# A change to a kernel

A Trainium2 kernel in raw Bass. Each change is traced through the code before it is run; then its result is given, and at the end why.

## The inputs

From the reference program:

~~~python
kernel_name = 'mk_xattn_ffn_d1_seqx_r8_f8f17d'
~~~

The reference program's inputs, by name, type and shape:

~~~text
x: float32 [2, 256, 256]
ctx_512: float32 [2, 512, 64]
L0_xattn_Wq: float32 [2048, 256]
L0_xattn_w_kc_q: float32 [16, 128, 192]
L0_xattn_w_kc_kv: float32 [16, 128, 64]
L0_xattn_W_qr: float32 [16, 192, 64]
L0_xattn_W_kr: float32 [16, 64, 64]
L0_xattn_Wo: float32 [256, 2048]
L0_ffn_gate_weight: float32 [32, 256]
L0_ffn_e_score_correction_bias: float32 [32]
L0_ffn_w1: float32 [32, 128, 256]
L0_ffn_w3: float32 [32, 128, 256]
L0_ffn_w2: float32 [32, 256, 128]
L0_ffn_ws1: float32 [128, 256]
L0_ffn_ws3: float32 [128, 256]
L0_ffn_ws2: float32 [256, 128]
~~~

## The kernel

This version passes the check below. Parts that the changes do not touch are left out, as marked.

~~~python
from contextlib import ExitStack
import numpy as np
import concourse.bass as bass
from concourse import mybir
ALU = mybir.AluOpType
ACT = mybir.ActivationFunctionType
AX = mybir.AxisListType
F32 = mybir.dt.float32
F32R = mybir.dt.float32r
U32 = mybir.dt.uint32
BF16 = mybir.dt.bfloat16
F16 = mybir.dt.float16
P = 128
B, S, D = 2, 256, 256
L, DC = 512, 64
H, K, R, CQ = 16, 128, 64, 192
T = B * S
TT = T // P
ND = D // P
LC = L // P
HALF = CQ // 2
E, G, GE, TOPG, TOPK, I = 32, 4, 8, 2, 4, 128
# ... lines 23 to 31 left out
WM = HG * (D + CQ)
WG = NPG * NQT * P + NPG * P
WN = HG * (DC + D)
WGRP = WM + WG + WN
TILES = H * B * (S // P)
TPG = TILES // NG
WE = 2 * ND * I + D
NX = E + 1
BLK = 64
NU = E
DIR = 12
NG_U = NU - DIR
XG, XS, YS, GS = 4, 4, 4, 4
NK = TT * TOPK
C_LT, C_ONE, C_IOTA, C_PAD, C_VAL, C_TS, C_TI, C_END = 0, P, P + E, P + E + BLK, P + 2 * E + BLK, P + 2 * E + BLK + NK, \
    P + 3 * E + BLK + NK, P + 4 * E + BLK + NK
C_OV, C_END = C_END, C_END + E
C_ST, C_EX, C_DG, C_END = C_END, C_END + E, C_END + 2 * E, C_END + 3 * E
CODE_TAKEN, CODE_EXPERT, CODE_OWN = 1 << 20, 8192, 4096
LOWEST, KILLED, GONE = -3.0e38, -3.1e38, 3.0e38
# ... lines 52 to 58 stand in the diff
def build(nc, x, ctx_kv, w_attn, w_gate, gate_bias, w_exp, rope_q, rope_kv, ident_in, iota_in, w_sh, moe_c, iota_t, xn_dram, y_dram, out):
    with ExitStack() as stack:
        def sb(name, shape, dt=F32):
            return stack.enter_context(nc.sbuf_tensor(name, shape, dt))
        def sem(name):
            return stack.enter_context(nc.semaphore(name))
        x_sb = sb("x_sb", [P, TT, D])
        xn = sb("xn", [P, TT, D])
        xnT = sb("xnT", [P, 2, ND, T], F32R)
        nmat = sb("nmat", [P, NP, D])
        rope = sb("rope", [P, NQT, 2, S])
        rtmp = sb("rtmp", [P, 4, T])
        kdup = sb("kdup", [P, 2, B * L], F32R)
        prob = sb("prob", [P, 3, L])
        pT = sb("pT", [P, PR, LC, S])
        ctmp = sb("ctmp", [P, 2, S])
        ctT = sb("ctT", [P, NP, T])
        kv = sb("kv", [P, B * LC, DC])
        kvr = sb("kvr", [P, B * LC, 2, DC])
        kvb = sb("kvb", [P, B * LC, 3, DC], BF16)
        kvtab = sb("kvtab", [P, LC, 2, DC])
# ... lines 80 to 83 left out
        stat = sb("stat", [P, 2 * TT, 6])
        mv = sb("mv", [P, 2 * TT, 2])
        std = sb("std", [P, 2 * TT, 1])
        rstd = sb("rstd", [P, 2 * TT, 1])
# ... lines 88 to 109 stand in the diff
        pickr = sb("pickr", [P, NK], U32)
        key = sb("key", [P, 2, NK], U32)
        own = sb("own", [P, NK], U32)
        topw = sb("topw", [P, 2, TT, TOPK])
        over = sb("over", [P, 3, E])
        found = sb("found", [P, E])
        idx = sb("idx", [P, NU], U32)
        eo = sb("eo", [P, E], U32)
        place = sb("place", [P, NK], U32)
        placef = sb("placef", [P, 3, NK])
        wsum = sb("wsum", [P, TT, 3])
        wslot = sb("wslot", [P, DIR])
        tokf = sb("tokf", [P, DIR])
        shift = sb("shift", [P, TT, 1])
        empty = sb("empty", [BLK, 2 * NU])
# ... lines 125 to 134 left out
        gmat = sb_early("gmat", [P, NPG, NQT, P])
        early.close()
        wall = sb("wall", [P, E * WE])
        bank = [stack.enter_context(nc.psum_tensor(f"bank{i}", [P, 512], F32)) for i in range(8)]
        work = bank[0:2]
        s_ps = (bank[2], bank[3], bank[4], bank[6])
# ... lines 141 to 156 left out
        inv_ps = bank[7][0:BLK, 0:2 * NU]
# ... lines 158 to 160 left out
        acc_ps = (bank[4], bank[7])
        sw_ps = bank[7][0:BLK, D:D + 2 * DIR]
# ... lines 163 to 165 left out
        def wq(g, i, dc):
            a = half_of(g) + i * (D + CQ) + dc * P
            return wring[:, a:a + P]
        def wkcq(g, i):
            a = half_of(g) + i * (D + CQ) + D
# ... lines 171 to 180 left out
        def woT(g, i):
            a = half_of(g) + WM + WG + HG * DC + i * D
            return wring[:, a:a + D]
# ... lines 184 to 189 left out
        lgT = masked[:, :, :].rearrange("p t e -> p (t e)")
        eq_v = prob[:, 0, :]
        sh_s, sh_g = prob[:, 1, :], prob[:, 2, :]
# ... lines 193 to 206 left out
        one_hot = kdup[:, :, :].rearrange("p a t -> p (a t)").rearrange("p (r i t) -> p r i t", r=2, i=2)
        yd = xnT[:, :, :, :].rearrange("p a d t -> p (a d t)").rearrange("p (r i a d) -> p r i a d", r=2, i=2, a=2)
        tokens = rt_flat[:, 2 * T:3 * T]
        w_both = ct_flat[:, 6 * T:6 * T + 2 * NK * DIR].rearrange("p (s i e) -> p s i e", s=2, e=DIR)
        y4 = ctT[:, :, :].rearrange("p n t -> p (n t)").rearrange("p (t k d) -> p t k d", t=TT, k=TOPK)
        iota_both = moe[:, C_OV:C_EX].rearrange("p (s e) -> p s e", s=2)
        iota_ex, diag_e = moe[:, C_EX:C_DG], moe[0:E, C_DG:C_END]
        lower, ones_e, iota_b = moe[:, C_LT:C_ONE], moe[:, C_ONE:C_IOTA], moe[:, C_IOTA:C_PAD]
# ... lines 215 to 221 stand in the diff
        wide = xn[:, 2:4, :].rearrange("p t (s m) -> p t s m", s=2)
        def f(ap):
            return ap.bitcast(F32)
        d_x = sem("d_x"); d_kv = sem("d_kv"); d_const = sem("d_const"); d_rope = sem("d_rope"); d_gate = sem("d_gate")
        d_wm = [[sem(f"d_wm{i}_{j}") for j in range(HG)] for i in range(2)]
        d_wg = [sem(f"d_wg{i}") for i in range(2)]
        d_wn = [sem(f"d_wn{i}") for i in range(2)]
        d_ws = sem("d_ws")
        d_sh = sem("d_sh"); d_moe = sem("d_moe"); d_xn = [sem(f"d_xn{i}") for i in range(TT)]
        d_xg = [sem(f"d_xg{i}") for i in range(XG)]; d_yu = [sem(f"d_yu{i}") for i in range(YS // 2)]
        d_y4 = [sem(f"d_y4{i}") for i in range(TT * TOPK)]
        d_out = sem("d_out")
        chain_v = sem("chain_v")
        chain_p = sem("chain_p")
        ln_std = sem("ln_std"); ln_mv = sem("ln_mv"); ln_xn = sem("ln_xn")
        kv_roped = sem("kv_roped")
        xT_mm = sem("xT_mm"); xT_hi = sem("xT_hi"); xT_lo = sem("xT_lo")
        kT_mm = sem("kT_mm"); kT_hi = sem("kT_hi"); kT_lo = sem("kT_lo")
        wk_full = sem("wk_full"); wk_out = sem("wk_out"); m_lo = sem("m_lo")
        rope_a = sem("rope_a"); rope_p = sem("rope_p")
        q_lo = sem("q_lo")
        s_mm = sem("s_mm"); s_max = sem("s_max"); s_exp = sem("s_exp"); s_inv = sem("s_inv")
        p_hi = sem("p_hi"); p_lo = sem("p_lo"); d_pT = [sem(f"d_pT{i}") for i in range(PR)]; kv_parts = sem("kv_parts")
        t_mm = sem("t_mm"); t_out = sem("t_out"); t_outv = sem("t_outv")
        r_mm = sem("r_mm"); s_wide = sem("s_wide"); pv_mm = sem("pv_mm"); c_half = sem("c_half"); c_sum = sem("c_sum")
        o_mm = sem("o_mm"); x1_done = sem("x1_done"); x1_stat = sem("x1_stat"); x2_std = sem("x2_std"); x2_mv = sem("x2_mv"); x2_n = sem("x2_n")
        y_mm = sem("y_mm"); y_fa = sem("y_fa"); n_mm = sem("n_mm"); n_ev = sem("n_ev"); rs_done = sem("rs_done"); lg_n = sem("lg_n")
        gs_mm = sem("gs_mm"); gate_c = sem("gate_c")
        lgT_mm = sem("lgT_mm"); lgT_ev = sem("lgT_ev"); lg_mm = sem("lg_mm"); lg_sc = sem("lg_sc")
        sh1_mm = sem("sh1_mm"); sh3_mm = sem("sh3_mm"); sh_silu = sem("sh_silu"); sh_gated = sem("sh_gated")
        sh_mm = sem("sh_mm"); sh_sum = sem("sh_sum")
        em_done = sem("em_done"); const_b = sem("const_b"); hot_done = sem("hot_done"); cnt_mm = sem("cnt_mm"); rank_mm = sem("rank_mm"); ov_done = sem("ov_done")
        base_mm = sem("base_mm"); cmp_done = sem("cmp_done"); eo_mm = sem("eo_mm"); eo_done = sem("eo_done")
        one_done = sem("one_done"); r_done = sem("r_done")
        inv_mm = sem("inv_mm"); idx_done = sem("idx_done")
        placed = sem("placed")
        xt_mm = sem("xt_mm"); xt_ev = sem("xt_ev"); hu_mm = sem("hu_mm"); su_done = sem("su_done"); gu_done = sem("gu_done")
# ... lines 259 to 265 stand in the diff
            {0: "-N1", 3: "M0 M1", 6: "A0 B0 M2", 7: "G0 M3 C0", 9: "z0 A1 B1", 10: "R0 R1 R2", 11: "C1", 12: "G1", 14: "P0 P1", 15: "P2 N0"},
# ... lines 267 to 272 stand in the diff
                yield (g, s[1], int(s[2])) if s[0] == "-" else (g + 1, s[0], int(s[1]))
        PROLOGUE = [(0, s[0], int(s[1])) for s in "W6 M0 W2 X0 M1 W3 A0 B0 x0 G0 C0 M2 W5 z0 M3 R0 K0 R1 R2 A1 B1 C1 G1".split()]
        SEQ = PROLOGUE + [s for t in range(TILES) for s in steps(t)]
# ... lines 276 to 284 left out
        def await_out(eng, hb):
            eng.wait_ge((t_out, t_outv)[hb % 2], hb // 2 + 1)
# ... lines 287 to 294 left out
        def rope_tile(eng, link, g, j, k, scratch):
# ... lines 296 to 301 left out
            eng.tensor_tensor(t0.rearrange("p (b s) -> p b s", b=B), own.rearrange("p (b s) -> p b s", b=B), cos, ALU.mult)
            link(eng.tensor_tensor(t1.rearrange("p (b s) -> p b s", b=B), other.rearrange("p (b s) -> p b s", b=B), sin,
                                   ALU.mult))
            return eng.tensor_tensor(roped[:, j, k, :], t0, t1, ALU.add)
# ... lines 306 to 315 left out
        def _(sp):
            sp.dma_start(x_sb[:, :, :], x).then_inc(d_x, 16)
            def load_group(g, part):
                if part[0] == "m":
                    a, n, s = int(part[1]) * (D + CQ), D + CQ, d_wm[g % 2][int(part[1])]
                else:
                    a, n, s = {"g": (WM, WG, d_wg[g % 2]), "n": (WM + WG, WN, d_wn[g % 2])}[part]
                sp.dma_start(wring[:, half_of(g) + a:half_of(g) + a + n], w_attn[g, :, a:a + n]).then_inc(s, 16)
            load_group(0, "m0")
            sp.dma_start(ident[:, :], ident_in).then_inc(d_const, 16)
            for i in range(1, HG):
                load_group(0, f"m{i}")
            sp.dma_start(kv[:, :, :], ctx_kv).then_inc(d_kv, 16)
            sp.dma_start(kvtab[:, :, :, :], rope_kv).then_inc(d_kv, 16)
            sp.dma_start(rope[:, :, :, :], rope_q).then_inc(d_rope, 16)
# ... lines 331 to 334 left out
            sp.dma_start(gateT[:, :, :], w_gate).then_inc(d_gate, 16)
            sp.dma_start(bias[:, :], gate_bias).then_inc(d_gate, 16)
            sp.dma_start(iota[:, :], iota_in).then_inc(d_gate, 16)
            sp.wait_ge(kv_roped, 1)
            sp.dma_start(moe[:, 0:C_END], moe_c).then_inc(d_moe, 16)
            def load_expert(e):
                sp.dma_start(wall[:, e * WE:(e + 1) * WE], w_exp[e]).then_inc(d_ws, 16)
            def turn(t):
                hb = t // 2
# ... lines 344 to 350 stand in the diff
            loads.update({21 + 2 * i: [(3, part)] for i, part in enumerate(("m0", "m1", "m2", "m3", "g", "n"))})
            room = {35: 1, 37: 2, 39: 3, 41: 4, 43: 5, 51: 8, 53: 12, 55: 16, 57: 20, 59: 24, 61: 28}
            held = 0
            for t in range(1, TILES, 2):
                turn(t)
                for g, part in loads.get(t, ()):
                    sp.wait_ge(wk_full, N_DONE[g - 2])
                    load_group(g, part)
                while held < room.get(t, 0):
                    n = [(held + 1) * WE <= end for end in regions].index(True)
                    if n == 0:
                        sp.wait_ge(wk_full, N_DONE[NG - 2])
                    elif n == 1:
                        sp.wait_ge(wk_full, N_DONE[NG - 1])
                    elif n == 2:
                        sp.wait_ge(wk_full, max(*Q_DONE[NG - 1], N_DONE[NG - 1]))
                    elif n == 3:
                        await_ropes(sp)
                    else:
                        sp.wait_ge(q_lo, NP)
                    load_expert(held)
                    held += 1
            sp.wait_ge(q_lo, NP)
            sp.dma_start(w_shared, w_sh).then_inc(d_sh, 16)
            sp.wait_ge(s_mm, TILES)
            sp.dma_start(tokens, iota_t).then_inc(d_iota, 16)
# ... lines 377 to 379 left out
            for tt in range(TT):
                sp.wait_ge(x2_n, tt + 1)
                sp.dma_start(xn_dram[tt * P:(tt + 1) * P, :], xn[:, tt, :]).then_inc(d_xn[tt], 16)
            for j in range(NG_U // 2):
                sp.wait_ge(yu_ev, j + 1)
                r = 2 * j % YS
                sp.dma_start(y_dram[2 * j * P:(2 * j + 2) * P, :].rearrange("(r p) d -> p r d", r=2), yu[:, r:r + 2, :]) \
                  .then_inc(d_yu[j % (YS // 2)], 16)
            for tt in range(TT):
                sp.wait_ge(fin, tt + 1)
                sp.dma_start(out[tt * P:(tt + 1) * P, :], x_sb[:, tt, :]).then_inc(d_out, 16)
            sp.wait_ge(d_out, 16 * TT)
        @block.tensor
        def _(pe):
# ... lines 394 to 397 left out
            def fill(n):
                for _ in range(n):
                    pe.matmul(pv_ps[:, 0:S], prob[:, 0, 0:P], prob[:, 0, 0:S], start=True, stop=True)
            def bank_free(u):
                if u >= 2:
# ... lines 403 to 405 left out
                    elif kind in "RP":
# ... lines 407 to 411 left out
            def step(g, kind, i):
# ... lines 413 to 441 left out
                elif kind in "RP":
# ... lines 443 to 451 left out
                    else:
                        pe.matmul(work[u % 2][:, :], gmat[:, j, i, :], roped[:, j, i, :],
                                  start=False, stop=True, skip_group_check=True).then_inc(wk_full, 1)
# ... lines 455 to 469 left out
                elif kind == "O":
# ... lines 471 to 473 left out
                    for tt in range(TT):
                        mm = pe.matmul(o_ps[tt // 2][:, (tt % 2) * D:(tt % 2 + 1) * D], ctT[:, i, tt * P:(tt + 1) * P],
                                       nmat[:, i, :], start=(i == 0 and tt % 2 == 0), stop=(i == NP - 1 and tt % 2 == 1),
                                       skip_group_check=True)
                        if i == NP - 1 and tt % 2 == 1:
                            mm.then_inc(o_mm, 1)
                elif kind == "S":
                    for tt in range(TT):
                        pe.matmul(o_ps[tt // 2][:, (tt % 2) * D:(tt % 2 + 1) * D], ident[:, :], x_sb[:, tt, :],
                                  start=False, stop=False, skip_group_check=True)
            def scores(t):
                n, hh, st = t // 4, (t // 2) % 2, t % 2
                p, b = divmod(n, 2)
                pe.wait_ge(q_lo, p + 1)
                if t == 0:
                    pe.wait_ge(kT_lo, 2)
                if t >= 4:
                    if t % 2 == 0:
                        pe.wait_ge(s_exp, t - 3)
                    else:
                        pe.wait_ge(p_lo, (t - 4) // 2 + 1)
                q = qsp[:, p % QR, hh, b * S + st * P:b * S + (st + 1) * P]
                pe.matmul(s_ps[t % 4][:, :], q, kdup[:, 0, b * L:(b + 1) * L], start=True, stop=False)
                pe.matmul(s_ps[t % 4][:, :], q, kdup[:, 1, b * L:(b + 1) * L], start=False, stop=True) \
                  .then_inc(s_mm, 1)
            def transposes(t):
                hb = t // 2
                pe.wait_ge(s_exp, t + 1)
                if hb >= 1:
                    await_out(pe, hb - 1)
                for lc in range(LC):
                    mm = pe.transpose(t_ps[:, lc * P:(lc + 1) * P], probs[hb % 2][:, lc * P:(lc + 1) * P],
# ... lines 506 to 512 left out
            def attend(n):
# ... lines 514 to 518 left out
                for lc in range(LC):
                    for hh in range(2):
                        pe.matmul(pv_ps[hh * DC:(hh + 1) * DC, 0:P], kvr[:, b * LC + lc, 0, :],
                                  turned[:, (2 * n + hh) % PR, lc, :], start=(lc == 0), stop=(lc == LC - 1))
                if n == 0:
                    pe.wait_ge(kv_parts, 1)
                for hh in range(2):
                    pe.wait_ge(d_pT[(2 * n + hh) % PR], 16 * ((2 * n + hh) // PR + 1))
                for lc in range(LC):
                    for i, (a, c) in enumerate(PRODUCTS):
                        for hh in range(2):
                            mm = pe.matmul(pv_ps[hh * DC:(hh + 1) * DC, P:S], kvb[:, b * LC + lc, c, :],
                                           turned_hl[:, (2 * n + hh) % PR, a * LC + lc, :], start=(lc == 0 and i == 0),
                                           stop=(lc == LC - 1 and i == len(PRODUCTS) - 1))
                            if lc == LC - 1 and i == len(PRODUCTS) - 1:
                                mm.then_inc(pv_mm, 1)
            pe.wait_ge(fill_in, 1)
# ... lines 536 to 547 stand in the diff
                if late == 1 and n >= 0:
                    quotients(n)
                for s in steps(t):
                    step(*s)
                if t % 2 == 0:
                    transposes(t)
            for n in range((TILES - 2 - ALAG) // 4 + 1, GRPS):
                if n > (TILES - 1 - ALAG) // 4:
# ... lines 556 to 569 left out
            def keep_busy(n, into=0):
                for _ in range(n):
                    pe.matmul(bank[into][:, :], kdup[:, 0, 0:P], kdup[:, 0, 0:L], start=True, stop=True)
# ... lines 573 to 578 left out
            def slot_weights():
                pe.wait_ge(w_one, 1)
                for k in range(NK):
                    mm = pe.matmul(sw_ps, f(one_r[:, k, :]), w_both[:, :, k, :], start=(k == 0), stop=(k == NK - 1))
                mm.then_inc(sw_mm, 1)
            def combine(p):
                pe.wait_ge(yu_ev, NG_U // 2 + p + 1)
                pe.wait_ge(oh_done, p + 1)
                for i in range(2):
                    for hl in range(2):
# ... lines 589 to 597 stand in the diff
                for u in (2 * j, 2 * j + 1):
                    pe.wait_ge(d_xg[u % XG], 16 * (u // XG + 1))
                    for dc in range(ND):
                        mm = pe.transpose(xt_ps[:, (u % 2 * ND + dc) * P:(u % 2 * ND + dc + 1) * P],
                                          xg[:, u % XG, dc * P:(dc + 1) * P], ident[:, :])
                mm.then_inc(xt_mm, 1)
            def hidden(j):
# ... lines 605 to 613 left out
                mm.then_inc(hu_mm, 1)
# ... lines 615 to 621 left out
            def out_rows(j):
# ... lines 623 to 625 left out
                if j >= 2:
                    pe.wait_ge(yu_ev, j - 1)
                for u in (2 * j, 2 * j + 1):
                    for s, w in enumerate((over_w[u], u * WE)):
                        mm = pe.matmul(yu_ps[j % 2][s * BLK:(s + 1) * BLK, (u % 2) * D:(u % 2 + 1) * D],
                                       gTu[:, u % GS, s * BLK:(s + 1) * BLK],
                                       wall[:, bass.ds(w + 2 * ND * I, D)], start=True, stop=True)
                mm.then_inc(yu_mm, 1)
# ... lines 634 to 638 left out
            def shared_out(k):
                for tt in range(2 * k, 2 * k + 2):
                    mm = pe.matmul(sy_ps[k][:, (tt % 2) * D:(tt % 2 + 1) * D], sh_g[:, tt * P:(tt + 1) * P],
                                   w_shared[:, 2 * ND * I:2 * ND * I + D], start=True, stop=True)
                mm.then_inc(sh_mm, 1)
            for k in range(TT // 2):
                pe.wait_ge(x1_done, k + 1)
                rows_T(k, r_ps, x_sb, y_mm)
# ... lines 647 to 653 left out
            for k in range(TT // 2):
                pe.wait_ge(x2_n, 2 * k + 2)
                rows_T(k, n_ps, xn, n_mm)
# ... lines 657 to 665 left out
            for tt in range(TT - 1):
                pe.matmul(rank_ps[:, (tt + 1) * E:], ones_b[:, :],
                          emask[:, tt, :].unsqueeze(1).to_broadcast([P, TT - 1 - tt, E]),
                          start=(tt == 0), stop=False, skip_group_check=True)
            mm = pe.matmul(rank_ps, lower_b[:, :], emask[:, :, :].rearrange("p t e -> p (t e)"), start=False, stop=True,
                           skip_group_check=True)
            mm.then_inc(rank_mm, 1)
            pe.matmul(base_ps, ones_e[0:E, 0:1].to_broadcast([E, P]), diag_e, start=True, stop=False, skip_group_check=True)
            pe.wait_ge(ov_done, 1)
            pe.matmul(base_ps, over[0:E, 2, 0:1].to_broadcast([E, P]), tri_s, start=False, stop=True, skip_group_check=True) \
# ... lines 676 to 682 left out
            for u in range(0, NU, 8):
# ... lines 684 to 687 left out
            for k in range(NK):
                if k % TOPK == 0:
                    pe.wait_ge(one_done, k // TOPK + 1)
                    pe.wait_ge(r_done, k // TOPK + 1)
                mm = pe.matmul(inv_ps, one_r[:, k, :], one_both[:, :, k, :], start=(k == 0), stop=(k == NK - 1))
# ... lines 693 to 699 left out
            for j in range(NU // 2 + 3):
                if j == 1:
                    hidden(0)
                if j < NU // 2:
                    x_rows(j)
                if j == 1:
                    slot_weights()
                if 2 <= j < NU // 2 + 2:
                    g_rows(j - 2)
                if 2 <= j <= NU // 2:
# ... lines 710 to 716 stand in the diff
        @block.scalar
        def _(act):
            act.wait_ge(ln_mv, TT)
            act.activation(std[:, 0:TT, 0], mv[:, 0:TT, 1], ACT.Sqrt, bias=epsc[:, :]).then_inc(ln_std, 1)
            act.activation(warm[:, 0:1], epsc[:, :], ACT.Exp)
            def step(g, kind, i):
# ... lines 723 to 732 left out
                elif kind == "G":
# ... lines 734 to 736 left out
                elif kind == "N":
                    act.copy(nmat[:, NPG * g + i, :], work[u % 2][:, 0:D]).then_inc(wk_out, 1)
                elif kind in "ABC":
# ... lines 740 to 744 left out
                elif kind in "RP" and i == NQT - 1:
# ... lines 746 to 752 left out
                elif kind == "X":
# ... lines 754 to 756 left out
                elif kind == "K":
                    act.wait_ge(kT_mm, 1)
                    for n in range(2):
                        act.copy(kdup[:, 0, n * L:(n + 1) * L], s_ps[n][:, :]).then_inc(kT_hi, 1)
            def exps(t):
                hb = t // 2
                act.wait_ge(s_max, t + 1)
                if t % 2 == 0 and hb >= 2:
                    act.wait_ge(t_mm, hb - 1)
                act.activation(probs[hb % 2] if t % 2 == 0 else s_ps[t % 4][:, :], s_ps[t % 4][:, :], ACT.Exp, bias=nmax[:, t:t + 1],
# ... lines 767 to 776 stand in the diff
                if hb >= PR:
                    act.wait_ge(pv_mm, 2 * ((hb - PR) // 2) + 2)
                act.copy(turned[:, hb % PR, :, :], t_ps[:, :].rearrange("p (c q) -> p c q", c=LC)).then_inc(t_out, 1)
# ... lines 780 to 786 left out
            for t in range(LOOK):
                exps(t)
            high_part(1)
            for t in range(TILES):
                if t % 2 == 0:
                    for u in range(t + LOOK, min(t + LOOK + 2, TILES)):
                        exps(u)
                    if t + LOOK < TILES:
                        high_part(t + LOOK + 1)
                n, late = divmod(t - CLAG, 4)
# ... lines 797 to 800 left out
                if t % 4 == 0:
                    prob_out(t)
            for n in range((TILES - 1 - CLAG) // 4 + 1, GRPS):
                quotient_rows(n)
            act.activation(warm[:, 1:2], epsc[:, :], ACT.Sqrt)
            for k in range(TT // 2):
                act.wait_ge(o_mm, k + 1)
                act.copy(x_sb[:, 2 * k:2 * k + 2, :].rearrange("p t d -> p (t d)"), o_ps[k][:, :]).then_inc(x1_done, 1)
# ... lines 809 to 811 left out
            def normal(tt):
                act.activation(xn[:, tt, :], x_sb[:, tt, :], ACT.Identity, bias=shift[:, tt, :], scale=rstd[:, TT + tt, :]) \
# ... lines 814 to 818 left out
            act.activation(sc[:, :, :], sfc[:, :, :], ACT.Sigmoid).then_inc(lg_sc, 1)
# ... lines 820 to 827 left out
            for tt in range(TT):
                ks = slice(tt * TOPK, (tt + 1) * TOPK)
                act.wait_ge(hot_done, tt + 1)
                act.activation(one_both[:, :, ks, :], hot_both[:, :, ks, :], ACT.Copy, scale=val_row[:, tt * TOPK:tt * TOPK + 1]) \
                   .then_inc(one_done, 1)
            act.wait_ge(sh3_mm, 1)
            def x_evict(j):
                act.wait_ge(xt_mm, j + 1)
                if j >= XS // 2:
                    act.wait_ge(hu_mm, j - XS // 2 + 1)
                r = 2 * j % XS
                act.copy(xTu[:, r:r + 2, :, :].rearrange("p r d q -> p (r d q)"), xt_ps[:, :]).then_inc(xt_ev, 1)
            def gT_evict(j):
                act.wait_ge(gt_mm, j + 1)
                if j >= GS // 2:
                    act.wait_ge(yu_mm, j - GS // 2 + 1)
                r = 2 * j % GS
                act.copy(gTu[:, r:r + 2, :].rearrange("p r n -> p (r n)"), gt_ps[:, 0:2 * P]).then_inc(gt_ev, 1)
            def silu(j):
                act.wait_ge(hu_mm, j + 1)
# ... lines 848 to 851 left out
            def weighted_high(p):
                j = NG_U // 2 + p
                act.wait_ge(yu_mm, j + 1)
                act.wait_ge(sw_done, 2)
                if p >= 2:
                    act.wait_ge(acc_mm, p - 1)
                for i in range(2):
                    last = act.activation(yd[:, p % 2, i, 0, :], yu_ps[j % 2][:, i * D:(i + 1) * D], ACT.Copy,
                                          scale=wslot[:, 2 * p + i:2 * p + i + 1])
                last.then_inc(yd_hi, 1)
# ... lines 862 to 871 left out
        def _(dve):
            links = [0]
            def link(ins):
                links[0] += 1
                ins.then_inc(chain_v, 1)
                dve.wait_ge(chain_v, links[0])
            def norm_rows(o, got, signal):
                dve.wait_ge(got, 1)
                link(dve.reciprocal(rstd[:, o:o + TT, 0], std[:, o:o + TT, 0]))
                for tt in range(TT):
                    dve.tensor_scalar(xn[:, tt, :], x_sb[:, tt, :], mv[:, o + tt, 0:1], rstd[:, o + tt, :],
                                      ALU.subtract, ALU.mult).then_inc(signal, 1)
            dve.memset(prob[:, 0, :], 0.0).then_inc(fill_in, 1)
# ... lines 885 to 896 left out
            def step(g, kind, i):
# ... lines 898 to 903 left out
                elif kind in "ABC":
# ... lines 905 to 909 left out
                elif kind in "xyz":
# ... lines 911 to 916 left out
                elif kind in "RP" and i == NQT - 1:
# ... lines 918 to 923 left out
                elif kind == "X":
# ... lines 925 to 928 left out
                elif kind == "K":
                    for n in range(2):
                        dve.wait_ge(kT_hi, n + 1)
                        dve.tensor_tensor(kdup[:, 1, n * L:(n + 1) * L], s_ps[n][:, :], f(kdup[:, 0, n * L:(n + 1) * L]),
                                          ALU.subtract).then_inc(kT_lo, 1)
            def row_max(t):
                dve.wait_ge(s_mm, t + 1)
                dve.tensor_reduce(nmax[:, t:t + 1], s_ps[t % 4][:, :], AX.X, ALU.max, negate=True).then_inc(s_max, 1)
# ... lines 937 to 945 left out
            def prob_out(t):
                hb = t // 2
                dve.wait_ge(t_mm, hb + 1)
                if hb >= PR:
                    dve.wait_ge(pv_mm, 2 * ((hb - PR) // 2) + 2)
                dve.tensor_copy(turned[:, hb % PR, :, :], t_ps[:, :].rearrange("p (c q) -> p c q", c=LC)).then_inc(t_outv, 1)
# ... lines 952 to 958 stand in the diff
                dve.wait_ge(pv_mm, 2 * n + 2)
                dve.wait_ge(c_half, n + 1)
# ... lines 961 to 979 stand in the diff
                if late == 0 and n >= 0:
                    ctx(n)
                for s in steps(t):
                    step(*s)
            inverse(GRPS - 1)
            for n in range((TILES - 1 - CLAG) // 4 + 1, GRPS):
                ctx(n)
            dve.wait_ge(gs_mm, 1)
            dve.scalar_tensor_tensor(gateT[:, :, :], gsum_ps.unsqueeze(1).to_broadcast([P, ND, E]), -1.0 / D, gateT[:, :, :],
                                     ALU.mult, ALU.add).then_inc(gate_c, 1)
            for tt in range(TT):
                if tt % 2 == 0:
                    dve.wait_ge(x1_done, tt // 2 + 1)
                dve.bn_stats(stat[:, TT + tt, :], x_sb[:, tt, :]).then_inc(x1_stat, 1)
# ... lines 994 to 999 left out
            dve.scalar_tensor_tensor(shift[:, :, 0], mv[:, TT:2 * TT, 0], -1.0, rstd[:, TT:2 * TT, 0], ALU.mult, ALU.mult).then_inc(rs_done, 1)
# ... lines 1001 to 1003 left out
            dve.tensor_tensor(sfc[:, :, :], g_ps.rearrange("p (t e) -> p t e", t=TT), rstd[:, TT:2 * TT, :].to_broadcast([P, TT, E]),
                              ALU.mult).then_inc(lg_n, 1)
            def route():
                dve.wait_ge(lg_sc, 1)
                link(dve.tensor_tensor(sfc[:, :, :], sc[:, :, :], bias[:, :].unsqueeze(1).to_broadcast([P, TT, E]), ALU.add))
                for tt in range(TT):
                    for g in range(G):
                        last = dve.max(g8[:, tt, g, :], sfc[:, tt, g * GE:(g + 1) * GE])
                link(last)
                link(dve.tensor_tensor(gs[:, :, 0:G], g8[:, :, :, 0], g8[:, :, :, 1], ALU.add))
# ... lines 1014 to 1021 left out
                link(dve.tensor_tensor(masked[:, :, :].rearrange("p t (g e) -> p (t g) e", g=G),
                                       sfc[:, :, :].rearrange("p t (g e) -> p (t g) e", g=G),
                                       gmask[:, :, :].rearrange("p t g -> p (t g)").unsqueeze(2)
                                       .to_broadcast([P, TT * G, GE]), ALU.mult))
                link(dve.tensor_scalar(masked[:, :, :], masked[:, :, :], 0.0, None, ALU.add))
                for tt in range(TT):
                    last = dve.max(etop[:, tt, :], masked[:, tt, :])
                link(last)
                link(dve.tensor_copy(ekill[:, :, 0:TOPK], etop[:, :, 0:TOPK]))
                for tt in range(TT):
                    last = dve.match_replace(eleft[:, tt, :], ekill[:, tt, :], masked[:, tt, :], GONE)
                link(last)
                dve.tensor_tensor(emask[:, :, :], masked[:, :, :], eleft, ALU.not_equal).then_inc(em_done, 1)
            def top_weights():
                eq = eq_v.rearrange("p (t k e) -> p t k e", t=TT, k=TOPK)
                sel = sel_b.rearrange("p (t k e) -> p t k e", t=TT, k=TOPK)
# ... lines 1038 to 1046 left out
            def slots():
# ... lines 1048 to 1050 left out
                dve.tensor_scalar(over[0:E, 2, :], over[0:E, 1, :], -8388608.0, 0.0, ALU.add, ALU.max).then_inc(ov_done, 1)
# ... lines 1052 to 1063 left out
                dve.tensor_scalar(eo[0:E, :], eo_ps, float(E - 1), float(WE), ALU.min, ALU.mult).then_inc(eo_done, 1)
# ... lines 1065 to 1067 left out
                for tt in range(TT):
                    ks = slice(tt * TOPK, (tt + 1) * TOPK)
                    dve.tensor_tensor(hot_both[:, :, ks, :], iota_both.unsqueeze(2).to_broadcast([P, 2, TOPK, E]),
                                      key[:, :, ks].unsqueeze(3).to_broadcast([P, 2, TOPK, E]), ALU.is_equal).then_inc(hot_done, 1)
                link(dve.tensor_scalar(pickr[:, :], picki[:, :], BLK - 1, None, ALU.bitwise_and))
                for tt in range(TT):
                    ks = slice(tt * TOPK, (tt + 1) * TOPK)
                    dve.tensor_tensor(one_r[:, ks, :], iota_b.unsqueeze(1).to_broadcast([P, TOPK, BLK]),
                                      pickr[:, ks].unsqueeze(2).to_broadcast([P, TOPK, BLK]), ALU.is_equal).then_inc(r_done, 1)
                dve.tensor_scalar(own[:, :], picki[:, :], CODE_OWN, None, ALU.bitwise_and)
                dve.tensor_scalar(key_e[:, :], picki[:, :], (E - 1) * CODE_EXPERT, None, ALU.bitwise_and)
            def places():
# ... lines 1080 to 1088 left out
                dve.tensor_scalar(place[:, :], placef[:, 1, :], float(NG_U * P - 1), None, ALU.min).then_inc(placed, 1)
            def weight_ones():
                tw = topw[:, 1, :, :].rearrange("p t k -> p (t k)")
                dve.tensor_tensor(w_both, hot_both[:, :, :, NG_U:NU],
                                  tw.unsqueeze(1).unsqueeze(3).to_broadcast([P, 2, NK, DIR]), ALU.mult).then_inc(w_one, 1)
                link(dve.tensor_copy(tokf[:, :], idx[:, NG_U:NU]))
            def hot_rows(p):
                if p == 0:
                    dve.wait_ge(d_iota, 16)
                    dve.wait_ge(sw_mm, 1)
                    for n in range(2):
                        dve.tensor_copy(wslot[n * BLK:(n + 1) * BLK, :], sw_ps[:, n * DIR:(n + 1) * DIR]).then_inc(sw_done, 1)
                    dve.wait_ge(sw_done, 2)
                if p >= 2:
                    dve.wait_ge(acc_mm, p - 1)
                for i in range(2):
                    mm = dve.tensor_scalar(one_hot[:, p % 2, i, :], tokens, tokf[:, 2 * p + i:2 * p + i + 1], None, ALU.is_equal)
                mm.then_inc(oh_done, 1)
            def weighted_rows(p):
                j = NG_U // 2 + p
                dve.wait_ge(yu_mm, j + 1)
                if p >= 2:
                    dve.wait_ge(acc_mm, p - 1)
                dve.wait_ge(yd_hi, p + 1)
                for i in range(2):
                    last = dve.scalar_tensor_tensor(yd[:, p % 2, i, 1, :], yu_ps[j % 2][:, i * D:(i + 1) * D], wslot[:, 2 * p + i:2 * p + i + 1],
                                                    yd[:, p % 2, i, 0, :].bitcast(F32), ALU.mult, ALU.subtract)
                last.then_inc(yu_ev, 1)
            def add_rows(lo, hi):
                for i in range(lo, hi):
                    tt, k = divmod(i, TOPK)
                    dve.wait_ge(d_y4[i], 16)
                    link(dve.scalar_tensor_tensor(x_sb[:, tt, :], y4[:, tt, k, :], topw[:, 0, tt, k:k + 1], x_sb[:, tt, :],
                                                  ALU.mult, ALU.add))
            def tables():
                dve.wait_ge(inv_mm, 1)
                link(dve.scalar_tensor_tensor(empty[:, :].rearrange("p (s u) -> p s u", s=2), inv_ps.rearrange("p (s u) -> p s u", s=2), 0.0,
                                              pad_row[0:BLK, :].unsqueeze(1).to_broadcast([BLK, 2, NU]), ALU.is_equal, ALU.mult))
                for n in range(2):
                    dve.scalar_tensor_tensor(idx[n * BLK:(n + 1) * BLK, :], inv_ps[:, n * NU:(n + 1) * NU], -1.0,
                                             empty[:, n * NU:(n + 1) * NU], ALU.add, ALU.add).then_inc(idx_done, 1)
            def gated(j):
# ... lines 1131 to 1133 left out
                dve.tensor_tensor(gu[:, :, :], hu_ps[j % 2][:, :].rearrange("p (r n) -> p r n", r=2)[:, :, I:2 * I], su[:, :, :],
                                  ALU.mult).then_inc(gu_done, 1)
            def y_evict(j):
                dve.wait_ge(yu_mm, j + 1)
# ... lines 1138 to 1140 left out
                dve.tensor_copy(yu[:, r:r + 2, :].rearrange("p r n -> p (r n)"), yu_ps[j % 2][:, :]).then_inc(yu_ev, 1)
# ... lines 1142 to 1148 left out
            dve.tensor_tensor(sh_g, sh_ps[1][:, :], sh_s, ALU.mult).then_inc(sh_gated, 1)
# ... lines 1150 to 1152 left out
            def shared_sum(k):
                dve.wait_ge(sh_mm, k + 1)
                for tt in range(2 * k, 2 * k + 2):
                    dve.tensor_tensor(x_sb[:, tt, :], sy_ps[k][:, (tt % 2) * D:(tt % 2 + 1) * D], x_sb[:, tt, :], ALU.add) \
                       .then_inc(sh_sum, 1)
            shared_sum(0)
            for j in range(1, NU // 2 + 2):
                if j <= NU // 2:
# ... lines 1161 to 1163 left out
                if j - 2 >= NG_U // 2 - 1 and j - 1 - NG_U // 2 < DIR // 2:
                    hot_rows(j - 1 - NG_U // 2)
                if 2 <= j < NG_U // 2 + 2:
                    y_evict(j - 2)
                elif j >= 2:
                    weighted_rows(j - 2 - NG_U // 2)
# ... lines 1170 to 1180 stand in the diff
            def link(ins):
                links[0] += 1
                ins.then_inc(chain_p, 1)
                pool.wait_ge(chain_p, links[0])
            pool.wait_ge(d_kv, 32)
            hd = DC // 2
            for b in range(B):
                rows = slice(b * LC, (b + 1) * LC)
                pool.tensor_tensor(kvr[:, rows, 0, :], kv[:, rows, :], kvtab[:, :, 0, :], ALU.mult)
                pool.tensor_tensor(kvr[:, rows, 1, 0:hd], kv[:, rows, hd:DC], kvtab[:, :, 1, 0:hd], ALU.mult)
                link(pool.tensor_tensor(kvr[:, rows, 1, hd:DC], kv[:, rows, 0:hd], kvtab[:, :, 1, hd:DC], ALU.mult))
            link(pool.tensor_tensor(kvr[:, :, 0, :], kvr[:, :, 0, :], kvr[:, :, 1, :], ALU.add))
# ... lines 1193 to 1203 left out
            def kv_split():
                rest = rtmp[:, 2, :].rearrange("p (n d) -> p n d", d=DC)
                whole, part = kvr[:, :, 0, :], [kvb[:, :, i, :] for i in range(3)]
                link(pool.tensor_scalar(rest, whole, 1.0 / P_SCALE, None, ALU.mult))
# ... lines 1208 to 1225 left out
            def collect(tt, k):
                i = tt * TOPK + k
                pool.indirect_dma_start(y4[:, tt, k, :], None, y_dram, bass.IndirectOffsetOnAxis(place[:, i:i + 1], 0)) \
                    .then_inc(d_y4[i], 16)
# ... lines 1230 to 1233 left out
                gather(u)
            for u in range(XG, NU):
                gather(u)
            pool.wait_ge(placed, 1)
# ... lines 1238 to 1246 stand in the diff
def rope_tables(length, dim):
    inv = (np.float32(1.0) / np.float32(10000.0) ** (np.arange(0, dim, 2, dtype=np.float32) / np.float32(dim)))
    f = np.arange(length, dtype=np.float32)[:, None] * inv.astype(np.float32)[None, :]
    return np.repeat(np.sin(f), 2, axis=-1), np.repeat(np.cos(f), 2, axis=-1)
# ... lines 1251 to 1254 left out
def kernel(x, ctx_512, L0_xattn_Wq, L0_xattn_w_kc_q, L0_xattn_w_kc_kv, L0_xattn_W_qr, L0_xattn_W_kr, L0_xattn_Wo,
# ... lines 1256 to 1262 left out
    x_l = c(a(x).reshape(TT, P, D).transpose(1, 0, 2))
    kv_l = c(a(ctx_512).reshape(B * LC, P, DC).transpose(1, 0, 2))
    w_attn = np.zeros((NG, P, WGRP), f32)
    wq = a(L0_xattn_Wq).reshape(NG, HG, K, D)
# ... lines 1267 to 1283 left out
    w_attn[:, :, o + HG * DC:] = a(L0_xattn_Wo).T.reshape(NG, HG, K, D).transpose(0, 2, 1, 3).reshape(NG, K, HG * D)
# ... lines 1285 to 1297 left out
    sin_k, cos_k = rope_tables(L, DC)
# ... lines 1299 to 1328 left out
~~~

## The check

Each version is built for the chip and then run in the instruction-level simulator with its race detector on. The run must end, and the outputs must be finite and agree with the reference within bounds. A version can fail by a data race, a semaphore race, a deadlock, NaN or inf, wrong values, a read of memory that it has not written, or a refusal by the build. The simulator fills memory that was never written with NaN and refuses most reads of bytes that still belong to an earlier tile.

## Change 1, to the kernel above

~~~diff
--- before.py
+++ after.py
@@ -52,7 +52,9 @@
 SPL_M = 3
 GRPS = TILES // 4
 QR, PR = 3, 4
-LOOK, ALAG, CLAG = 2, 5, 7
+LOOK, AHEAD, ALAG, CLAG = 2, 4, 5, 7
+SCORE_AT = {8: 6, 9: 6, 10: 7, 11: 7, 48: 45, 49: 45}
+PLANES = 3
 PACE = 3
 P_SCALE = 32768.0
 PRODUCTS = ((0, 0), (0, 1), (0, 2), (1, 0), (1, 1))
@@ -88,22 +90,21 @@
         nmax = sb("nmax", [P, TILES])
         psum_e = sb("psum_e", [P, TILES])
         rsum = sb("rsum", [P, TILES])
-        sc = sb("sc", [P, TT, E])
-        sfc = sb("sfc", [P, TT, E])
+        expert_rows = sb("expert_rows", [P, 4, TT, E])
+        sc, sfc, masked, slotf = (expert_rows[:, i, :, :] for i in range(4))
+        plane = expert_rows[:, :, :, :].rearrange("p i t e -> p (i t e)").bitcast(F16)
         g8 = sb("g8", [P, TT, G, 8])
         gs = sb("gs", [P, TT, 8])
         gtop = sb("gtop", [P, TT, 8])
         gkill = sb("gkill", [P, TT, 8])
         gleft = sb("gleft", [P, TT, 8])
         gmask = sb("gmask", [P, TT, G])
-        masked = sb("masked", [P, TT, E])
         etop = sb("etop", [P, TT, 8])
         ekill = sb("ekill", [P, TT, 8])
         emask = sb("emask", [P, TT, E], BF16)
         lower_b = sb("lower_b", [P, P], BF16)
         ones_b = sb("ones_b", [P, P], BF16)
         code8 = sb("code8", [P, TT, 8])
-        slotf = sb("slotf", [P, TT, E])
         ranklo = sb("ranklo", [P, TT, E])
         picki = sb("picki", [P, NK], U32)
         key_e = sb("key_e", [P, NK], U32)
@@ -215,7 +216,7 @@
         pad_row, val_row = moe[:, C_PAD:C_VAL], moe[:, C_VAL:C_TS]
         tri_s, tri_i = moe[0:E, C_TS:C_TI], moe[0:E, C_TI:C_OV]
         probs = [prob[:, 0, :], prob[:, 1, :]]
-        planes = [prob[:, 2, :].bitcast(F16), xn[:, 0:2, :].rearrange("p t d -> p (t d)").bitcast(F16)]
+        planes = [prob[:, 2, :].bitcast(F16), plane, xn[:, 0:2, :].rearrange("p t d -> p (t d)").bitcast(F16)]
         pT_flat = pT[:, :, :, :].rearrange("p r c s -> p (r c s)")
         turned = pT_flat[:, 0:PR * L].rearrange("p (r c q) -> p r c q", r=PR, c=LC)
         turned_hl = pT_flat[:, PR * L:2 * PR * L].bitcast(F16).rearrange("p (r a q) -> p r a q", r=PR, a=2 * LC)
@@ -259,7 +260,7 @@
         gt_mm = sem("gt_mm"); gt_ev = sem("gt_ev"); yu_mm = sem("yu_mm"); yu_ev = sem("yu_ev")
         fill_in = sem("fill_in"); q_own = sem("q_own"); q_swap = sem("q_swap")
         d_iota = sem("d_iota"); w_one = sem("w_one"); sw_mm = sem("sw_mm"); sw_done = sem("sw_done")
-        oh_done = sem("oh_done"); yd_hi = sem("yd_hi"); acc_mm = sem("acc_mm")
+        acc_end = sem("acc_end"); oh_done = sem("oh_done"); yd_hi = sem("yd_hi"); acc_mm = sem("acc_mm")
         fin = sem("fin")
         PLAN = [
             {2: "M0", 3: "M1", 4: "-P0 -P1 -P2 A0", 5: "-N0 -N1", 6: "B0", 7: "C0 G0", 8: "M2 M3", 9: "A1 G1", 10: "B1 R0 R1 R2", 11: "C1", 13: "N0", 15: "P0 P1 P2"},
@@ -267,6 +268,8 @@
             {1: "-N1", 2: "M0", 3: "M1", 6: "A0 B0", 7: "M2 C0", 8: "G0 M3", 10: "A1 B1", 11: "R0 R1 R2 C1", 13: "N0", 14: "G1", 15: "N1"},
             {0: "-P0 -P1 -P2", 2: "O0 O1 O2 O3", 8: "O4", 11: "S0", 15: "O5 O6"},
         ]
+        def scored(t):
+            return [u for u in range(AHEAD, TILES) if SCORE_AT.get(u, u - AHEAD) == t]
         def steps(t):
             g = t // TPG
             for s in PLAN[g].get(t % TPG, "").split():
@@ -344,7 +347,7 @@
                 if hb >= PR:
                     sp.wait_ge(pv_mm, 2 * ((hb - PR) // 2) + 2)
                 sp.wait_ge(p_lo, hb + 1)
-                sp.dma_start_transpose(turned_hl[:, hb % PR, :, :], planes[hb % 2]).then_inc(d_pT[hb % PR], 16)
+                sp.dma_start_transpose(turned_hl[:, hb % PR, :, :], planes[hb % PLANES]).then_inc(d_pT[hb % PR], 16)
             regions = (WGRP, 2 * WGRP, 2 * WGRP + SPL_M * 2 * WE, 2 * WGRP + SPL_M * 2 * WE + 4 * NQT * T,
                        2 * WGRP + SPL_M * 2 * WE + 4 * NQT * T + NPG * NQT * T)
             loads = {9 + 2 * i: [(2, part)] for i, part in enumerate(("m0", "m1", "m2", "m3", "g", "n"))}
@@ -536,12 +539,11 @@
             for s in PROLOGUE:
                 step(*s)
             pe.wait_ge(kT_lo, 2)
-            for t in range(LOOK):
+            for t in range(AHEAD):
                 scores(t)
             for t in range(TILES):
-                if t % 2 == 0:
-                    for u in range(t + LOOK, min(t + LOOK + 2, TILES)):
-                        scores(u)
+                for u in scored(t):
+                    scores(u)
                 n, late = divmod(t - ALAG, 4)
                 if late == 0 and n >= 0:
                     attend(n)
@@ -589,9 +591,19 @@
                         for tt in range(TT):
                             mm = pe.matmul(acc_ps[tt // 2][:, (tt % 2) * D:(tt % 2 + 1) * D],
                                            one_hot[:, p % 2, i, tt * P:(tt + 1) * P], yd[:, p % 2, i, hl, :],
-                                           start=(p == 0 and i == 0 and hl == 0 and tt % 2 == 0),
-                                           stop=(p == DIR // 2 - 1 and i == 1 and hl == 1 and tt % 2 == 1), skip_group_check=True)
+                                           start=(p == 0 and i == 0 and hl == 0 and tt % 2 == 0), stop=False, skip_group_check=True)
                 mm.then_inc(acc_mm, 1)
+            def combine_last(p):
+                pe.wait_ge(yu_ev, NG_U // 2 + p + 1)
+                pe.wait_ge(oh_done, p + 1)
+                for tt in range(TT):
+                    for i in range(2):
+                        for hl in range(2):
+                            mm = pe.matmul(acc_ps[tt // 2][:, (tt % 2) * D:(tt % 2 + 1) * D],
+                                           one_hot[:, p % 2, i, tt * P:(tt + 1) * P], yd[:, p % 2, i, hl, :],
+                                           start=False, stop=(i == 1 and hl == 1 and tt % 2 == 1), skip_group_check=True)
+                    if tt % 2 == 1:
+                        mm.then_inc(acc_end, 1)
             def x_rows(j):
                 if j >= 1:
                     pe.wait_ge(xt_ev, j)
@@ -710,7 +722,9 @@
                     hidden(j - 1)
                 if j == NU // 2 + 1:
                     out_rows(j - 2)
-                if j - 3 >= NG_U // 2:
+                if j == NU // 2 + 2:
+                    combine_last(DIR // 2 - 1)
+                elif j - 3 >= NG_U // 2:
                     combine(j - 3 - NG_U // 2)
                 if 2 <= j < NU // 2 + 1:
                     out_rows(j - 2)
@@ -767,10 +781,10 @@
                                accum_out=psum_e[:, t:t + 1]).then_inc(s_exp, 1)
             def high_part(t):
                 hb = t // 2
-                if hb >= 2:
-                    act.wait_ge(d_pT[(hb - 2) % PR], 16 * ((hb - 2) // PR + 1))
+                if hb >= PLANES:
+                    act.wait_ge(d_pT[(hb - PLANES) % PR], 16 * ((hb - PLANES) // PR + 1))
                 act.wait_ge(s_exp, t + 1)
-                act.activation(planes[hb % 2][:, 0:L], s_ps[t % 4][:, :], ACT.Copy, scale=P_SCALE).then_inc(p_hi, 1)
+                act.activation(planes[hb % PLANES][:, 0:L], s_ps[t % 4][:, :], ACT.Copy, scale=P_SCALE).then_inc(p_hi, 1)
             def prob_out(t):
                 hb = t // 2
                 act.wait_ge(t_mm, hb + 1)
@@ -952,7 +966,7 @@
             def low_part(t):
                 hb = t // 2
                 dve.wait_ge(p_hi, hb + 1)
-                dve.scalar_tensor_tensor(planes[hb % 2][:, L:2 * L], s_ps[t % 4][:, :], P_SCALE, planes[hb % 2][:, 0:L],
+                dve.scalar_tensor_tensor(planes[hb % PLANES][:, L:2 * L], s_ps[t % 4][:, :], P_SCALE, planes[hb % PLANES][:, 0:L],
                                          ALU.mult, ALU.subtract).then_inc(p_lo, 1)
             def ctx(n):
                 p, b = divmod(n, 2)
@@ -961,19 +975,15 @@
                 dve.tensor_tensor(ctT[:, p, b * S:(b + 1) * S], pv_ps[:, 0:S], ctmp[:, n % 2, :], ALU.mult).then_inc(c_sum, 1)
             for s in PROLOGUE:
                 step(*s)
-            for t in range(LOOK):
+            for t in range(AHEAD):
                 row_max(t)
             for t in range(TILES):
                 if t % 2 == 0:
-                    for u in range(t + LOOK, min(t + LOOK + 2, TILES)):
-                        row_max(u)
-                    if t == 0:
-                        low_part(1)
-                else:
-                    if t + LOOK < TILES:
-                        low_part(t + LOOK)
-                    if t % 4 == 3:
-                        prob_out(t - 1)
+                    low_part(t + 1)
+                elif t % 4 == 3:
+                    prob_out(t - 1)
+                for u in scored(t):
+                    row_max(u)
                 if t >= 4 and t % 4 == 0:
                     inverse(t // 4 - 1)
                 n, late = divmod(t - CLAG, 4)
@@ -1170,11 +1180,18 @@
                 if j - 4 >= NG_U // 2:
                     p = j - 4 - NG_U // 2
                     add_rows(PACE * p, PACE * (p + 1))
-            add_rows(PACE * (DIR // 2 - 2), NK)
-            dve.wait_ge(acc_mm, DIR // 2)
-            for tt in range(TT):
-                dve.tensor_tensor(x_sb[:, tt, :], acc_ps[tt // 2][:, (tt % 2) * D:(tt % 2 + 1) * D], x_sb[:, tt, :], ALU.add) \
-                   .then_inc(fin, 1)
+            def add_sum(tt):
+                dve.wait_ge(acc_end, tt // 2 + 1)
+                return dve.tensor_tensor(x_sb[:, tt, :], acc_ps[tt // 2][:, (tt % 2) * D:(tt % 2 + 1) * D], x_sb[:, tt, :], ALU.add)
+            add_rows(PACE * (DIR // 2 - 2), NK - 2)
+            for tt in range(2):
+                add_sum(tt).then_inc(fin, 1)
+            add_rows(NK - 2, NK - 1)
+            add_sum(2).then_inc(fin, 1)
+            link(add_sum(TT - 1))
+            dve.wait_ge(d_y4[NK - 1], 16)
+            dve.scalar_tensor_tensor(x_sb[:, TT - 1, :], y4[:, TT - 1, TOPK - 1, :], topw[:, 0, TT - 1, TOPK - 1:TOPK], x_sb[:, TT - 1, :],
+                                     ALU.mult, ALU.add).then_inc(fin, 1)
         @block.gpsimd
         def _(pool):
             links = [0]
@@ -1238,9 +1255,11 @@
             for r in range(YS // 2):
                 pool.wait_ge(d_yu[r], 16 * (NG_U // YS))
             G2 = NG_U // 2
-            gates = {0: (acc_mm, 1), 1: (yu_mm, G2 + 2), 3: (hu_mm, G2 + 4), 5: (yu_mm, G2 + 3), 6: (hu_mm, G2 + 5), 8: (yu_mm, G2 + 4),
-                     9: (hu_mm, G2 + 6), 11: (yu_mm, G2 + 5)}
+            gates = {1: (acc_mm, 1), 2: (yu_mm, G2 + 2), 3: (hu_mm, G2 + 4), 4: (acc_mm, 2), 5: (yu_mm, G2 + 3), 6: (hu_mm, G2 + 5),
+                     7: (acc_mm, 3), 8: (yu_mm, G2 + 4), 9: (hu_mm, G2 + 6), 10: (acc_mm, 4), 11: (yu_mm, G2 + 5)}
             for i in range(NK):
+                if i == 0:
+                    pool.wait_ge(sw_mm, 1)
                 if i in gates:
                     pool.wait_ge(*gates[i])
                 collect(*divmod(i, TOPK))
~~~

### Trace

1. Hunks in order.
   - Constants AHEAD=4, SCORE_AT, PLANES=3.
   - `sc`, `sfc`, `masked`, `slotf` become slices of `expert_rows`; `plane` is its F16 view.
   - `planes` gains a middle entry; the `xn` plane becomes index 2.
   - New semaphore `acc_end`; new `scored(t)`.
   - SP transposes from `planes[hb % PLANES]`.
   - PE: scores run four ahead; `combine_last` is added and used at the last trip.
   - ACT: `high_part` waits for the DMA of hb-3.
   - DVE: `low_part`, `prob_out` and `row_max` are reordered; the tail becomes `add_sum`.
   - Pool: gates change, and `sw_mm` is awaited before collect 0.

2. Sizes. TT=4, E=32, so `expert_rows` holds 4*4*32 = 512 fp32 per partition, the same bytes as the four old tensors. `plane` is 1024 F16 = 2L, which equals `prob[:, 2, :]` (512 fp32) and `xn[:, 0:2, :]` (2*256 fp32). Indexing `expert_rows[:, i, :, :]` leaves [P, TT, E], so `masked[:, :, :].rearrange("p t e -> p (t e)")` keeps its shape. The transpose dtype stays 2-byte, its destination stays in SBUF, and it still issues only from SP. The sizes visible from `stat` onward (192, 64, 32, 32, 256, 256, 256 bytes) are multiples of 32, so they do not disturb the 32-byte alignment that the Trainium skill's DMA page asks for. The base before them is in left-out lines.

3. `scored`, by hand. t=0:[4], 1:[5], 2:[6], 3:[7], 4:[], 5:[], 6:[8,9], 7:[10,11], 8:[12], up to 43:[47], 44:[], 45:[48,49], 46:[50], 59:[63]. Every tile appears once and in ascending order, so the `s_mm` and `s_max` counts keep their meaning.

4. Can a score overwrite a live bank? Scores(2) and (3) already followed (0) and (1) with nothing between them, so the prologue boundary is the same. Scores(4) waits `s_exp` >= 1, and exps(0) has then moved bank 2 to `probs[0]`. Scores(5) waits `p_lo` >= 1, which is low_part(1), the last reader of its in-place exponentials. Scores(9) waits `p_lo` >= 3, scores(49) waits >= 23 (low_part(45)), and scores(63) waits >= 30. Each names the exact last reader of s_ps[t % 4].

5. Can the three engines lock? Scores(u), odd, at trip u-4 needs low_part(u-4), which DVE issues at trip u-5. Even u needs exps(u-4), which ACT issues at trip u-6. Row_max(t+3) is at DVE trip t-1, before ACT trip t asks for it.
   - Special trips: exps(8), (9) at ACT trip 6 need DVE trip 6, where low_part(7) comes first. Its high_part(7) is at ACT trip 4. Exps(10), (11) at ACT trip 8 need trip 7; exps(48), (49) at trip 46 need trip 45.
   - DVE trip 3: prob_out(2) waits transposes(2) at PE trip 2, whose `await_out` of hb 0 is served by ACT trip 0.
   - DVE trip 7: row_max(10), (11) precede ctx(0). Scores(10) needs `s_exp` >= 7 (ACT trip 4) and scores(11) needs `p_lo` >= 4 (DVE trip 6). Attend(0) at PE trip 5 is earlier. No cycle.

6. Does an earlier score outrun its q? Scores(16) at trip 12 needs `q_lo` 3, while pair 2's C0 is at trip 7. Scores(24) at 20 needs C1 at 11; scores(32) at 28 needs C0 at 23 and z0 at 25; scores(48) at 45 needs C0 at 39; scores(56) at 52 needs C1 at 43. The step bodies are partly left out, but the schedule positions all precede their scores. The q ring is overwritten only by pair p+3: pair 3 at trip 15 against tiles 0..7, which are already scored at trip 3. At every trip DVE has passed at least as many row_max waits as before: at trip 4, up to tile 7 in both versions.

7. Plane reuse. High_part of hb=3 writes plane 0 after `d_pT[0]` >= 16, the DMA of hb 0. For hb=4 it is `d_pT[1]`; for hb=31 it is hb 28, slot 0, value 16*8=128. Slot hb-3 is next incremented by hb+1, whose DMA waits `p_lo` hb+2, later than this wait. So no second DMA can fill the count, the danger the Trainium skill's DMA page warns of. Low_part writes its half after `p_hi` and SP reads after `p_lo`.

8. Can SP stall the plane wait? Turn hb waits `pv_mm` for hb-4, and attend for that pair lies several PE trips earlier. After turn 35 SP waits for the N of PE trip 33; the next plane (hb 18, turn 37) is needed by high_part of hb 21 at ACT trip 40. It closes.

9. Who uses `expert_rows` across the boundary? Plane 1 serves hb 1, 4, ..., 31. The last DMA read is awaited by attend(15) through `d_pT[3]`, then comes `o_mm`, then `x1_done`, before router logits enter `sfc` and `masked`. Plane 2 ends with hb 29, and its part of `xn`, `xn[:, 0:2, :]`, is rewritten only after `x1_done`. Visible writers of the four slices are all router code. No visible line touches them before hb 1.

10. `combine` trips. NU//2=16, NG_U//2=10. j=13..17 give combine(0..4), so `acc_mm` ends at 5; j=18 gives `combine_last(5)`. Does anyone still want `acc_mm` 6? The DVE wait of 6 is removed; the others ask for at most p-1 = 4, and the gates for 4. `combine_last` waits `yu_ev` 16 and `oh_done` 6, both supplied by DVE trips 17 and 16. It keeps start=False, so bank 4 and bank 7 accumulate onto bits set in combine(0). The (i, hl) order per tt is the same set of four products.

11. Bank conflict in the tail? `acc_end` 1 follows the last write of bank 4, with bank 7 written next, so DVE reads `acc_ps[0]` while PE writes another bank. The PSUM page says matmuls start and complete in program order, so the increment on tt=1 covers tt=0. tt 2 and 3 wait for 2.

12. Tail adds. The loop covers i=0..11 at j=14..17. Then 12 and 13 are added, sums 0 and 1 raise `fin` to 2, add 14, sum 2 raises it to 3, sum 3 is linked, and i=15 is added after `d_y4[15]`, `fin` 4. Each x_sb[tt] has all four adds and one sum before its `fin`. The read of `x_sb[:, 3, :]` by the last instruction follows `link(add_sum(TT - 1))`, which the DVE page's stale-read warning requires.

13. Pool gates. Collect 0 now waits `sw_mm` 1 instead of `acc_mm` 1. y4 covers 4096 floats of ctT; if `ct_flat` is its flat view, `w_both` at 3072..3455 lies under i=12 and 13. Its only printed reader is `slot_weights`, closed by `sw_mm`, as is `one_r`. The y_dram stores are awaited by `d_yu` at 16*5. Progress: add_rows(0,3) at DVE j=14 needs `acc_mm` 1 and `yu_mm` 12, both PE j=13. Add_rows(3,6) at j=15 needs `hu_mm` 14, `acc_mm` 2, `yu_mm` 13, PE j=14. The last, at j=17, needs `hu_mm` 16, `acc_mm` 4, `yu_mm` 15, PE j=16. Combine(3) there needs weighted_rows(3) of DVE j=15. No cycle.

14. Weighing. No fault was met. The riskiest new accesses are plane 1 over the router tensors, closed by the `d_pT` wait in attend(15), and collect 0 into y4, closed by `pool.wait_ge(sw_mm, 1)`. What remains is aliasing in left-out lines. The forecast is a pass.

Verdict before the run: it passes the check (chance of passing: 87 in 100).

### Result

The version passed the check. It also gave the right result on a Trainium2 chip.

## Why change 1 passed

A near version was refused by the build:

~~~text
AssertionError: ran out of SBUF while allocating tensor gmat (dt.float32[128, 2, 3, 128]); need 3072B, have 2112B (base=227232, top=229344)
  line 1347, in kernel: build(nc, *aps, xn_dram, y_dram, out)
  line 138, in build: gmat = sb_early("gmat", [P, NPG, NQT, P])
  line 132, in sb_early: return early.enter_context(nc.sbuf_tensor(name, shape, dt))
~~~

From that version to this one:

~~~diff
--- before.py
+++ after.py
@@ -73,5 +73,4 @@
         kdup = sb("kdup", [P, 2, B * L], F32R)
         prob = sb("prob", [P, 3, L])
-        plane = sb("plane", [P, 2 * L], F16)
         pT = sb("pT", [P, PR, LC, S])
         ctmp = sb("ctmp", [P, 2, S])
@@ -92,6 +91,7 @@
         psum_e = sb("psum_e", [P, TILES])
         rsum = sb("rsum", [P, TILES])
-        sc = sb("sc", [P, TT, E])
-        sfc = sb("sfc", [P, TT, E])
+        expert_rows = sb("expert_rows", [P, 4, TT, E])
+        sc, sfc, masked, slotf = (expert_rows[:, i, :, :] for i in range(4))
+        plane = expert_rows[:, :, :, :].rearrange("p i t e -> p (i t e)").bitcast(F16)
         g8 = sb("g8", [P, TT, G, 8])
         gs = sb("gs", [P, TT, 8])
@@ -100,5 +100,4 @@
         gleft = sb("gleft", [P, TT, 8])
         gmask = sb("gmask", [P, TT, G])
-        masked = sb("masked", [P, TT, E])
         etop = sb("etop", [P, TT, 8])
         ekill = sb("ekill", [P, TT, 8])
@@ -107,5 +106,4 @@
         ones_b = sb("ones_b", [P, P], BF16)
         code8 = sb("code8", [P, TT, 8])
-        slotf = sb("slotf", [P, TT, E])
         ranklo = sb("ranklo", [P, TT, E])
         picki = sb("picki", [P, NK], U32)
@@ -219,5 +217,5 @@
         tri_s, tri_i = moe[0:E, C_TS:C_TI], moe[0:E, C_TI:C_OV]
         probs = [prob[:, 0, :], prob[:, 1, :]]
-        planes = [prob[:, 2, :].bitcast(F16), plane[:, :], xn[:, 0:2, :].rearrange("p t d -> p (t d)").bitcast(F16)]
+        planes = [prob[:, 2, :].bitcast(F16), plane, xn[:, 0:2, :].rearrange("p t d -> p (t d)").bitcast(F16)]
         pT_flat = pT[:, :, :, :].rearrange("p r c s -> p (r c s)")
         turned = pT_flat[:, 0:PR * L].rearrange("p (r c q) -> p r c q", r=PR, c=LC)
~~~

The easiest break was space. Three rotating planes need one more buffer of 2 * L F16 values, 1024 * 2 = 2048 bytes per partition.

The near version bought it with `plane = sb("plane", [P, 2 * L], F16)` and kept `sc`, `sfc`, `masked` and `slotf` as separate tensors. The message says the early tensor `gmat` then needed 3072 B with 2112 B left (229344 - 227232), so it was 960 B short.

The passing version drops that tensor and lays `plane` over `expert_rows`. Its 4 * 4 * 32 fp32 values are the same 2048 bytes that the four router tensors already took. That leaves 2112 + 2048 = 4160 B, enough for `gmat` with 1088 B over. The limit comes from the message, the sizes from the code.

The overlay is sound only if the two uses never overlap in time. Plane 1 serves hb 1, 4, up to 31. Its last reader is the transposing DMA of hb 31, and PE waits for that in attend(15) at `pe.wait_ge(d_pT[(2 * n + hh) % PR], ...)`. The last projection step, `o_mm`, `x1_done` and the router chain come later, and in the printed lines only the router chain writes `sfc`, `sc` and `masked`; no write of `slotf` is printed. Within the rotation, `high_part` waits on the DMA of hb - 3 before it rewrites a plane.

The trace in hindsight. The forecast was right. Step 2 decided the space question by showing that `expert_rows` takes the same bytes as the four old tensors, though it never named the limit or what a separate plane would have cost. Step 9 closed the lifetime of the overlay, and step 7 the three-way rotation.

Step 6 rested partly on left-out step bodies. Step 2 left the base alignment of the plane open, and step 13 took `ct_flat` as the flat view of ctT. The pass in the simulator and the right result on the chip settle that this build and these runs work. They do not prove each of those assumptions separately.

To carry over. When a deeper buffer rotation adds a plane in a nearly full SBUF, check whether it takes new bytes or reuses old ones. For reused bytes, find the wait that puts the plane's last DMA read before the first write under the other names.
